# A change to a kernel

A Trainium2 kernel in Tile for eight cores. Each change is traced through the code before it is run; then its result is given, and at the end why.

## The inputs

From the reference program:

~~~python
kernel_name = 'mk_sandwich_d1_jaxref_r4_25b3a3'
~~~

The reference program's inputs, by name, type and shape, before any split over the cores:

~~~text
L0_attn_x: bfloat16 [16, 512, 256]
L0_attn_proj_local: bfloat16 [256, 256]
L0_attn_proj_global: bfloat16 [256, 256]
L0_attn_Wl_in: bfloat16 [768, 256]
L0_attn_bl_in: bfloat16 [768]
L0_attn_Wl_out: bfloat16 [256, 256]
L0_attn_bl_out: bfloat16 [256]
L0_attn_Wg_in: bfloat16 [768, 256]
L0_attn_bg_in: bfloat16 [768]
L0_attn_Wg_out: bfloat16 [256, 256]
L0_attn_bg_out: bfloat16 [256]
L0_attn_fusion_w: bfloat16 [2]
L0_attn_ln_gamma: bfloat16 [256]
L0_attn_ln_beta: bfloat16 [256]
L0_ffn_w_router: bfloat16 [256, 32]
L0_ffn_w_gate: bfloat16 [32, 256, 256]
L0_ffn_w_up: bfloat16 [32, 256, 256]
L0_ffn_w_down: bfloat16 [32, 256, 256]
~~~

## The kernel

This version passes the check below. Parts that the changes do not touch are left out, as marked.

~~~python
import numpy as np
import ml_dtypes
import concourse.bass as bass
from concourse import mybir
from concourse.libnrt import PhysicalAddress, get_dma_mask_from_physical, logical_to_physical_core_id
F32 = mybir.dt.float32
BF = mybir.dt.bfloat16
I32 = mybir.dt.int32
U32 = mybir.dt.uint32
ACT = mybir.ActivationFunctionType
OP = mybir.AluOpType
AX = mybir.AxisListType
GROUPS = [list(range(8))]
CAP = 320
SAFE = 76.0
PASS_MAX = 128.0
def input_shard_spec():
    ax = ("core_a", "core_b", "hbm")
    return {
        "L0_ffn_w_gate": (ax, None, None),
        "L0_ffn_w_up": (ax, None, None),
        "L0_ffn_w_down": (ax, None, None),
    }
def kernel(tc, ins, outs):
# ... lines 25 to 56 left out
    rows_d = [nc.dram_tensor(f"rows{w}", [256, 256], BF) for w in range(4)]
    TA = nc.dram_tensor("tokens_early", [6144, 256], BF)
    TB = nc.dram_tensor("tokens_late", [2048, 256], BF)
    Fl = nc.dram_tensor("f_local", [1280, 256], BF)
    Fa = nc.dram_tensor("f_all", [10240, 256], BF)
    FlB = nc.dram_tensor("f_local_late", [1536, 256], BF)
    FaB = nc.dram_tensor("f_all_late", [12288, 256], BF)
    with (
        tc.tile_pool(name="const", bufs=1) as cp,
        tc.tile_pool(name="work", bufs=2) as wp,
        tc.tile_pool(name="big", bufs=1) as bp,
        tc.tile_pool(name="pt", bufs=6) as ptp,
        tc.tile_pool(name="psS", bufs=2, space=bass.MemoryType.PSUM) as psS,
        tc.tile_pool(name="psO", bufs=2, space=bass.MemoryType.PSUM) as psO,
        tc.tile_pool(name="psM", bufs=1, space=bass.MemoryType.PSUM) as psM,
        tc.tile_pool(name="psQ", bufs=1, space=bass.MemoryType.PSUM) as psQ,
    ):
        def misc():
            return psM.tile([128, 512], F32, name="misc")
        def miscq():
            return psQ.tile([128, 512], F32, name="miscq")
        def miscb(shape):
            return psM.tile(shape, BF, name="misc")
        xs = cp.tile([128, 8, 256], BF, name="xs")
        xv = ins["L0_attn_x"].rearrange("b s d -> (b s) d").rearrange("(w r t p) d -> r p w t d", w=4, r=8, t=2, p=128)
        def load_x(w):
            nc.sync.dma_start(out=xs[:, 2 * w:2 * w + 2, :], in_=xv[bass.ds(pid, 1), :, w].rearrange("a p t d -> (a p) t d"))
        nc.scalar.preload_act_table_set("natural_log_exp_and_others")
        cbt = cp.tile([128, 1024], BF, name="cbt")
# ... lines 86 to 89 left out
        proj = [cp.tile([128, 2, 256], BF, name=f"proj{t}") for t in range(2)]
        win = [cp.tile([128, 6, 256], BF, name=f"win{t}") for t in range(2)]
        wout = [cp.tile([128, 2, 256], BF, name=f"wout{t}") for t in range(2)]
        binr = [cp.tile([1, 768], BF, name=f"binr{t}") for t in range(2)]
        bor = [cp.tile([1, 256], BF, name=f"bor{t}") for t in range(2)]
        def load_win(q, t):
            q.dma_start(out=win[t][:], in_=ins[f"L0_attn_W{names[t][0]}_in"].rearrange("(n p) j -> p n j", p=128))
        def load_proj(q, t):
            q.dma_start(out=proj[t][:], in_=ins[f"L0_attn_proj_{names[t]}"].rearrange("(i p) j -> p i j", p=128))
# ... lines 99 to 104 left out
        cft = cp.tile([128, 256], F32, name="cft")
        nc.gpsimd.dma_start(out=cft[:], in_=cf_d[:, :])
        fw = cp.tile([128, 2], BF, name="fw")
# ... lines 108 to 115 left out
        gam = cp.tile([128, 256], BF, name="gam")
        nc.gpsimd.dma_start(out=gam[:], in_=ins["L0_attn_ln_gamma"].rearrange("(o d) -> o d", o=1).to_broadcast([128, 256]))
        bet = cp.tile([128, 256], BF, name="bet")
        nc.gpsimd.dma_start(out=bet[:], in_=ins["L0_attn_ln_beta"].rearrange("(o d) -> o d", o=1).to_broadcast([128, 256]))
        wr = cp.tile([128, 2, 32], BF, name="wr")
        nc.sync.dma_start(out=wr[:], in_=ins["L0_ffn_w_router"].rearrange("(i p) e -> p i e", p=128))
        pct = cp.tile([128, 32], F32, name="pct")
        nc.sync.dma_start(out=pct[:], in_=pc_d[bass.ds(pid, 1)].rearrange("a p c -> (a p) c"))
        wg = cp.tile([128, 4, 2, 256], BF, name="wg")
        wu = cp.tile([128, 4, 2, 256], BF, name="wu")
        wd = cp.tile([128, 4, 2, 256], BF, name="wd")
        iotar = cp.tile([128, 128, 16], BF, name="iotar")
        ones = cp.tile([128, 128], BF, name="ones")
        nc.gpsimd.memset(ones[:], 1.0)
        onesf = cp.tile([1, 128], F32, name="onesf")
        nc.vector.memset(onesf[:], 1.0)
        land_t = cp.tile([128, 16640], BF, name="land")
        land = land_t[:, 0:16384]
        V = [land_t[:, 12288 + t * 2176:12288 + (t + 1) * 2176].rearrange("p (t h d) -> p t h d", t=8, h=16) for t in range(2)]
        Ve = cp.tile([128, 4, 16, 17], BF, name="Ve")
        for t in range(2):
            nc.gpsimd.memset(V[t][:, :, :, 16:17], 1.0)
        em1 = cp.tile([128, 2], F32, name="em1")
        zw = cp.tile([128, 512], BF, name="zw")
        nc.vector.memset(zw[:], 0.0)
        for _ in range(10):
            ps = psS.tile([128, 2, 512], F32, name="S")
            nc.tensor.matmul(ps[:, 0, :], lhsT=zw[:, 0:128], rhs=zw[:], start=True, stop=True, skip_group_check=True)
        def transp(dst, src, k=128):
            nc.tensor.transpose(dst, src, ident[0:k, 0:k])
        G = cp.tile([128, 10, 256], BF, name="G")
        hTe = cp.tile([128, 2, 1280], BF, name="hTe")
        aT = cp.tile([128, 2, 1280], BF, name="aT")
        ye = cp.tile([128, 4, 3, 256], BF, name="ye")
        def scratch(tile, off, shape):
            n = int(np.prod(shape))
            letters = "abc"[:len(shape)]
            flat = tile[:].rearrange("p x y -> p (x y)") if len(tile[:].shape) == 3 else tile[:].rearrange("p x y z -> p (x y z)")
            v = flat[:, off:off + n]
            if len(shape) == 1:
                return v
            return v.rearrange(f"p ({' '.join(letters)}) -> p {' '.join(letters)}", **{l: k for l, k in zip(letters, shape)})
        wf = [cp.tile([128, 2, 768], BF, name=f"wf{t}") for t in range(2)]
        wo_t = [cp.tile([128, 2, 256], BF, name=f"wo{t}") for t in range(2)]
        oTt = [cp.tile([128, 2, 256], BF, name=f"woT{t}") for t in range(2)]
        bcol = [cp.tile([128, 6], F32, name=f"bcol{t}") for t in range(2)]
        bvc = [cp.tile([128, 2], BF, name=f"bvc{t}") for t in range(2)]
        gmax = cp.tile([128, 2, 2], F32, name="gmax")
        def fold(ty):
            pT = scratch(hTe, 512 * ty, (2, 256))
            wT = scratch(ye, 1536 * ty, (2, 768))
            ps = psQ.tile([128, 2, 2, 128], BF, name="miscq")
# ... lines 168 to 171 left out
            ps = psS.tile([128, 2, 8, 128], BF, name="S")
# ... lines 173 to 184 left out
            for i in range(2):
                S = psS.tile([128, 2, 512], F32, name="S")
# ... lines 187 to 192 left out
        def bound(ty):
            bq = wp.tile([1, 256], BF, name="bq")
            nc.vector.tensor_scalar(out=bq[:], in0=binr[ty][:, 0:256], scalar1=0.25, scalar2=None, op0=OP.mult)
            pg = misc()
            for s in range(4):
                sl = slice(s * 128, (s + 1) * 128)
                for i in range(2):
                    nc.tensor.matmul(pg[:, sl], lhsT=wf[ty][:, i, sl], rhs=wf[ty][:, i, sl], start=(i == 0), stop=False, skip_group_check=True)
                br = bq[:, sl] if s < 2 else binr[ty][:, sl]
                nc.tensor.matmul(pg[:, sl], lhsT=br, rhs=br, start=False, stop=True, skip_group_check=True)
            yield
            gm = bp.tile([128, 4, 128], F32, name="gm")
            nc.vector.tensor_tensor(out=gm[:], in0=pg[:].rearrange("p (s d) -> p s d", s=4), in1=cbt[:, 640:768].unsqueeze(1).to_broadcast([128, 4, 128]), op=OP.mult)
            g4 = wp.tile([128, 4], F32, name="g4")
            nc.vector.tensor_reduce(out=g4[:], in_=gm[:], axis=AX.X, op=OP.add, apply_absolute_value=True)
            nc.vector.tensor_reduce(out=gmax[:, ty, :], in_=g4[:].rearrange("p (s c) -> p s c", s=2), axis=AX.X, op=OP.max)
        okc = cp.tile([128, 1], F32, name="okc")
        bad_i = cp.tile([1, 1], I32, name="bad_i")
        def bound_flag():
            g2 = wp.tile([128, 2], F32, name="g2")
            nc.vector.tensor_tensor(out=g2[:], in0=gmax[:, 0, :], in1=gmax[:, 1, :], op=OP.max)
            g2b = wp.tile([128, 2], BF, name="g2b")
            nc.vector.tensor_scalar(out=g2b[:], in0=g2[:], scalar1=1.01, scalar2=None, op0=OP.mult)
            pt = miscb([1, 2, 128])
            for s in range(2):
                transp(pt[:, s, :], g2b[:, s:s + 1])
            yield
            mq = wp.tile([1, 2], F32, name="mq")
            nc.vector.reduce_max(out=mq[:], in_=pt[:], axis=AX.X)
            pq = wp.tile([1, 2], F32, name="pq2")
            nc.vector.tensor_tensor(out=pq[:, 0:1], in0=mq[:, 0:1], in1=mq[:, 1:2], op=OP.mult)
            nc.vector.tensor_scalar(out=pq[:, 1:2], in0=pq[:, 0:1], scalar1=((SAFE - 1.0) / 257.0) ** 2, scalar2=None, op0=OP.is_le)
            nc.vector.tensor_scalar(out=bad_i[:], in0=pq[:, 1:2], scalar1=-1.0, scalar2=1.0, op0=OP.mult, op1=OP.add)
            po = misc()
            nc.tensor.matmul(po[:, 0:1], lhsT=onesf[:], rhs=pq[:, 1:2], start=True, stop=True)
            yield
            nc.vector.tensor_copy(out=okc[:], in_=po[:, 0:1])
            nc.vector.tensor_scalar(out=em1[:], in0=cft[:, 0:2], scalar1=okc[:], scalar2=None, op0=OP.mult)
        fbase = cp.tile([128, 8, 256], BF, name="fbase")
        b1_t = []
        def out_weights():
            fwf = wp.tile([128, 2], F32, name="fwf")
            fmx = wp.tile([128, 1], F32, name="fmx")
            nc.vector.reduce_max(out=fmx[:], in_=fw[:], axis=AX.X)
            nc.vector.tensor_scalar(out=fwf[:], in0=fw[:], scalar1=fmx[:], scalar2=None, op0=OP.subtract)
            fe = wp.tile([128, 2], F32, name="fe")
            fs = wp.tile([128, 1], F32, name="fs")
            nc.scalar.activation(out=fe[:], in_=fwf[:], func=ACT.Exp)
            nc.vector.reduce_sum(out=fs[:], in_=fe[:], axis=AX.X)
            nc.vector.reciprocal(out=fs[:], in_=fs[:])
            wsm = cp.tile([128, 2], F32, name="wsm")
            nc.vector.tensor_scalar(out=wsm[:], in0=fe[:], scalar1=fs[:], scalar2=None, op0=OP.mult)
            for ty in range(2):
                ps = miscb([128, 2, 2, 128])
                for j in range(2):
                    for n in range(2):
                        transp(ps[:, j, n, :], wout[ty][:, n, j * 128:(j + 1) * 128])
                yield
                nc.vector.tensor_scalar(out=oTt[ty][:].rearrange("p j (n d) -> p j n d", n=2), in0=ps[:], scalar1=wsm[:, ty:ty + 1], scalar2=None, op0=OP.mult)
                nc.vector.tensor_scalar(out=wo_t[ty][:], in0=oTt[ty][:], scalar1=okc[:], scalar2=None, op0=OP.mult)
            for ty in range(2):
                nc.vector.tensor_copy(out=bvc[ty][:], in_=bcol[ty][:, 4:6])
            ps = misc()
            for ty in range(2):
                for j in range(2):
                    nc.tensor.matmul(ps[0:1, 0:256], lhsT=bvc[ty][:, j:j + 1], rhs=oTt[ty][:, j, :], start=(ty == 0 and j == 0), stop=(ty == 1 and j == 1))
            yield
            b0 = wp.tile([1, 256], F32, name="b0")
            nc.vector.tensor_copy(out=b0[:], in_=ps[0:1, 0:256])
            for ty in range(2):
                nc.vector.scalar_tensor_tensor(out=b0[:], in0=bor[ty][:], scalar=wsm[0:1, ty:ty + 1], in1=b0[:], op0=OP.mult, op1=OP.add)
            brow = wp.tile([1, 256], BF, name="brow")
            nc.vector.tensor_copy(out=brow[:], in_=b0[:])
            ps = misc()
            nc.tensor.matmul(ps[:, 0:256], lhsT=ones[0:1, :], rhs=brow[:], start=True, stop=True)
            yield
            b1 = cp.tile([128, 256], BF, name="b1")
            nc.vector.tensor_copy(out=b1[:], in_=ps[:, 0:256])
            b1_t.append(b1)
            nc.gpsimd.tensor_copy(out=fbase[:], in_=b1[:].unsqueeze(1).to_broadcast([128, 8, 256]))
        def rsqrt_of(var_ap, n, nm, eps=1e-5):
            t = wp.tile([128, n], F32, name=nm + "e")
            r = wp.tile([128, n], F32, name=nm + "r")
            nc.scalar.activation(out=t[:], in_=var_ap, func=ACT.Ln, bias=cft[:, 3:4])
            nc.scalar.activation(out=r[:], in_=t[:], func=ACT.Exp, scale=-0.5)
            return r
        def stats2(srcs, nm):
            m = wp.tile([128, len(srcs), 2], F32, name="mv" + nm)
            for k, s in enumerate(srcs):
                st = wp.tile([128, 6], F32, name="st")
                nc.vector.bn_stats(out=st[:], in_=s)
                nc.vector.bn_aggr(out=m[:, k, :], in_=st[:])
            return m, rsqrt_of(m[:, :, 1], len(srcs), nm)
        QE = [land_t[:, t * 4096:(t + 1) * 4096].rearrange("p (c e n) -> p c e n", c=2, e=2) for t in range(2)]
        KT = [land_t[:, 8192 + t * 2048:8192 + (t + 1) * 2048].rearrange("p (c n) -> p c n", c=2) for t in range(2)]
        xn_t = {}
        def xstat(w):
            m, r = stats2([xs[:, 2 * w + k, :] for k in range(2)], "x")
            xn = cp.tile([128, 2, 256], BF, name=f"xn{w}")
            for k in range(2):
                nc.vector.tensor_scalar(out=xn[:, k, :], in0=xs[:, 2 * w + k, :], scalar1=m[:, k, 0:1], scalar2=r[:, k:k + 1], op0=OP.subtract, op1=OP.mult)
            xn_t[w] = xn
        def xln_t(w, ps=None):
            xn = xn_t[w]
            if ps is None:
                ps = psQ.tile([128, 2, 2, 128], BF, name="miscq")
            for c in range(2):
                for k in range(2):
                    transp(ps[:, c, k, :], xn[:, k, c * 128:(c + 1) * 128])
            return ps
        def xln_c(ps, act, xT=None):
            if xT is None:
                xT = wp.tile([128, 2, 256], BF, name="xT")[:]
            (nc.scalar.copy if act else nc.vector.tensor_copy)(out=xT.rearrange("p c (k d) -> p c k d", k=2), in_=ps[:])
            return xT
        def xln(w):
            return xln_c(xln_t(w), False)
        def proj_q(ty, xT, off):
            ps = miscq()
            for c in range(2):
                for i in range(2):
                    nc.tensor.matmul(ps[:, c * 256:(c + 1) * 256], lhsT=wf[ty][:, i, off + c * 128:off + (c + 1) * 128], rhs=xT[:, i, :], start=(i == 0), stop=(i == 1), skip_group_check=True)
            return ps
        def proj_v(ty, xT):
            ps = miscq()
            for k in range(2):
                for i in range(2):
                    nc.tensor.matmul(ps[:, k * 256:(k + 1) * 256], lhsT=xT[:, i, k * 128:(k + 1) * 128], rhs=wf[ty][:, i, 512:768], start=(i == 0), stop=(i == 1), skip_group_check=True)
            return ps
        def put_q(w, ty, ps):
            ws = slice(w * 256, (w + 1) * 256)
            qb = wp.tile([128, 2, 256], BF, name="qb")
            nc.vector.tensor_tensor(out=qb[:], in0=ps[:].rearrange("p (c d) -> p c d", c=2), in1=bcol[ty][:, 0:2].unsqueeze(2).to_broadcast([128, 2, 256]), op=OP.add)
            em = cft if w == 0 else em1
            for e in range(2):
                nc.vector.tensor_scalar(out=QE[ty][:, :, e, ws], in0=qb[:], scalar1=em[:, e:e + 1], scalar2=None, op0=OP.mult)
        def put_k(w, ty, ps):
            ws = slice(w * 256, (w + 1) * 256)
            for c in range(2):
                nc.scalar.activation(out=KT[ty][:, c, ws], in_=ps[:, c * 256:(c + 1) * 256], func=ACT.Identity, bias=bcol[ty][:, 2 + c:3 + c])
        def put_v(w, ty, ps):
            o = V[ty][:, 2 * w:2 * w + 2, :, 0:16]
            i = ps[:].rearrange("p (k h d) -> p k h d", k=2, h=16)
            if ty == 0:
                nc.vector.tensor_copy(out=o, in_=i)
            else:
                nc.scalar.copy(out=o, in_=i)
                nc.gpsimd.tensor_scalar(out=Ve[:, w], in0=V[1][:, 2 * w + 1], scalar1=float(np.e), scalar2=None, op0=OP.mult)
        def qkv(w):
            ps = xln_t(w)
            yield
            xT = xln_c(ps, True)
            yield
            ps = proj_q(0, xT, 0)
            yield
            put_q(w, 0, ps)
            ps = proj_q(0, xT, 256)
            yield
            put_k(w, 0, ps)
            yield
            ps = proj_v(0, xT)
            yield
            put_v(w, 0, ps)
            ps = proj_q(1, xT, 0)
            yield
            put_q(w, 1, ps)
            ps = proj_q(1, xT, 256)
            yield
            put_k(w, 1, ps)
            yield
            ps = proj_v(1, xT)
            yield
            put_v(w, 1, ps)
        def qkv_first(xT, ty):
            put_q(0, ty, proj_q(ty, xT, 0))
            put_k(0, ty, proj_q(ty, xT, 256))
            put_v(0, ty, proj_v(ty, xT))
        ON = cp.tile([128, 8, 2, 256], BF, name="ON")
        def normalize_g(po, g, c):
            pv = po[:].rearrange("p (f h) d -> p f h d", f=2)
            rc = wp.tile([128, 2, 8, 1], F32, name="rc")
            nc.vector.reciprocal(out=rc[:], in_=pv[:, :, :, 16:17])
            nc.vector.tensor_tensor(out=ON[:, 2 * g:2 * g + 2, 1, c * 128:(c + 1) * 128].rearrange("p f (h d) -> p f h d", h=8), in0=pv[:, :, :, 0:16], in1=rc[:].to_broadcast([128, 2, 8, 16]), op=OP.mult)
        def normalize(po, t, ty):
            rc = wp.tile([128, 16, 1], F32, name="rc")
            nc.vector.reciprocal(out=rc[:], in_=po[:, :, 16:17])
            nc.vector.tensor_tensor(out=ON[:, t, ty, :].rearrange("p (h d) -> p h d", h=16), in0=po[:, :, 0:16], in1=rc[:].to_broadcast([128, 16, 16]), op=OP.mult)
        def expo(S):
            P = ptp.tile([128, 2, 512], BF, name="P")
            nc.scalar.activation(out=P[:], in_=S[:], func=ACT.Exp)
            return P
        def local_unit(t, a):
            ts_ = slice(t * 128, (t + 1) * 128)
            S = psS.tile([128, 2, 512], F32, name="S")
            for c in range(2):
                for jj in range(2):
                    j = 2 * a + jj
                    pr = slice(32 * j, 32 * j + 32)
                    nc.tensor.matmul(S[:, jj, c * 256:(c + 1) * 256], lhsT=KT[0][pr, c, ts_], rhs=QE[0][pr, c, :, ts_], start=True, stop=True, skip_group_check=True)
            return expo(S)
        def local_mask(P):
            Pv = P[:].rearrange("p j (n q) -> p (j n) q", n=4)
            nc.vector.tensor_tensor(out=Pv, in0=Pv, in1=cbt[:, 512:640].unsqueeze(1).to_broadcast([128, 8, 128]), op=OP.mult)
        def local_pv(t, a, P, po):
            for jj in range(2):
                for c in range(2):
                    for e in range(2):
                        h = 8 * c + 2 * (2 * a + jj) + e
                        nc.tensor.matmul(po[:, h, :], lhsT=P[:, jj, c * 256 + e * 128:c * 256 + (e + 1) * 128], rhs=V[0][:, t, h, :], start=True, stop=True, skip_group_check=True)
        def global_unit(g, c, a, kt):
            qs = slice(g * 256, (g + 1) * 256)
            ks = slice(g * 256 + kt * 128, g * 256 + (kt + 1) * 128)
            S = psS.tile([128, 2, 512], F32, name="S")
            for jj in range(2):
                j = 2 * a + jj
                pr = slice(32 * j, 32 * j + 32)
                nc.tensor.matmul(S[:, jj, :], lhsT=KT[1][pr, c, ks], rhs=QE[1][pr, c, :, qs], start=True, stop=True, skip_group_check=True)
            P = expo(S)
            Pv = P[:].rearrange("p j (e h q) -> p (j e) h q", e=2, h=2)[:, :, kt, :]
            nc.gpsimd.tensor_tensor(out=Pv, in0=Pv, in1=cbt[:, 512:640].unsqueeze(1).to_broadcast([128, 4, 128]), op=OP.mult)
            return P
        def global_pv(g, c, a, Ps, po):
            for hf in range(2):
                for jj in range(2):
                    for e in range(2):
                        h = 8 * c + 2 * (2 * a + jj) + e
                        for kt in range(2):
                            vv = Ve[:, g, h, :] if (hf == 0 and kt == 1) else V[1][:, 2 * g + kt, h, :]
                            nc.tensor.matmul(po[:, hf * 8 + h - 8 * c, :], lhsT=Ps[kt][:, jj, e * 256 + hf * 128:e * 256 + (hf + 1) * 128], rhs=vv, start=(kt == 0), stop=(kt == 1), skip_group_check=True)
        def exact_attention():
# ... lines 423 to 428 left out
            for w in range(4):
                xT = xln_c(xln_t(w, miscb([128, 2, 2, 128])), False, scratch(aT, 0, (2, 256)))
                ONs = scratch(ye, 2048, (2, 2, 256))
                for ty in range(2):
                    ps = misc()
                    for c in range(2):
                        for i in range(2):
                            nc.tensor.matmul(ps[:, c * 256:(c + 1) * 256], lhsT=wf[ty][:, i, c * 128:(c + 1) * 128], rhs=xT[:, i, :], start=(i == 0), stop=(i == 1), skip_group_check=True)
                    qs_ = scratch(G, 512, (2, 256))
                    nc.vector.tensor_tensor(out=qs_, in0=ps[:].rearrange("p (c d) -> p c d", c=2), in1=bcol[ty][:, 0:2].unsqueeze(2).to_broadcast([128, 2, 256]), op=OP.add)
# ... lines 439 to 442 left out
                    for c in range(2):
                        for i in range(2):
                            nc.tensor.matmul(ps[:, c * 256:(c + 1) * 256], lhsT=wf[ty][:, i, 256 + c * 128:256 + (c + 1) * 128], rhs=xT[:, i, :], start=(i == 0), stop=(i == 1), skip_group_check=True)
                    kt_ = scratch(G, 1536, (2, 256))
                    nc.vector.tensor_tensor(out=kt_, in0=ps[:].rearrange("p (c d) -> p c d", c=2), in1=bcol[ty][:, 2:4].unsqueeze(2).to_broadcast([128, 2, 256]), op=OP.add)
                    ps = misc()
                    for k in range(2):
                        for i in range(2):
                            nc.tensor.matmul(ps[:, k * 256:(k + 1) * 256], lhsT=xT[:, i, k * 128:(k + 1) * 128], rhs=wf[ty][:, i, 512:768], start=(i == 0), stop=(i == 1), skip_group_check=True)
                    v_ = scratch(G, 1024, (2, 256))
                    nc.vector.tensor_copy(out=v_, in_=ps[:].rearrange("p (k d) -> p k d", k=2))
                    for qt in range(2):
                        kts = [qt] if ty == 0 else [0, 1]
                        k0, n = kts[0] * 128, 128 * len(kts)
                        for c in range(2):
                            for a in range(2):
                                S = psS.tile([128, 2, 512], F32, name="S")
# ... lines 460 to 468 left out
                                nmx = bp.tile([128, 2, 2], F32, name="nmx")
                                nc.vector.tensor_reduce(out=nmx[:], in_=Sv[:, :, :, 0:n], axis=AX.X, op=OP.max, negate=True)
                                sums = bp.tile([128, 4], F32, name="sums_")
# ... lines 472 to 478 left out
                                PT = scratch(hTe, 0, (4, 2, 128))
# ... lines 480 to 485 left out
                                rcs = bp.tile([128, 4], F32, name="rcs")
# ... lines 487 to 500 left out
        x1a = cp.tile([128, 8, 256], F32, name="x1a")
        ha = cp.tile([128, 8, 256], BF, name="ha")
        gate = cp.tile([128, 8], F32, name="gate")
        shift = cp.tile([128, 8], F32, name="shift")
        idf = cp.tile([128, 8], F32, name="idf")
        idsf = cp.tile([128, 4, 16], BF, name="idsf")
        every_t, idb_t, last = {}, {}, {}
        def post(w):
            t0 = 2 * w
            def pm(shape, dt):
                return (psM if w < 3 else psS).tile(shape, dt, name="misc" if w < 3 else "S")
            ps = pm([128, 2, 4, 128], BF)
            for k in range(2):
                for ty in range(2):
                    for c in range(2):
                        transp(ps[:, k, ty * 2 + c, :], ON[:, t0 + k, ty, c * 128:(c + 1) * 128])
            yield
            OT = bp.tile([128, 2, 4, 128], BF, name="OT")
            nc.vector.tensor_copy(out=OT[:], in_=ps[:])
            f = pm([128, 512], F32)
            for k in range(2):
                fk = f[:, k * 256:(k + 1) * 256]
                for ty in range(2):
                    for c in range(2):
                        nc.tensor.matmul(fk, lhsT=OT[:, k, ty * 2 + c, :], rhs=wo_t[ty][:, c, :], start=(ty == 0 and c == 0), stop=False, skip_group_check=True)
                nc.tensor.matmul(fk, lhsT=ident, rhs=fbase[:, t0 + k, :], start=False, stop=True, skip_group_check=True)
            yield
            m, r = stats2([f[:, k * 256:(k + 1) * 256] for k in range(2)], "lnA")
            z2 = bp.tile([128, 2, 256], F32, name="z2")
            z3 = wp.tile([128, 2, 256], BF, name="z3")
            for k in range(2):
                nc.vector.scalar_tensor_tensor(out=z2[:, k, :], in0=f[:, k * 256:(k + 1) * 256], scalar=m[:, k, 0:1], in1=gam[:], op0=OP.subtract, op1=OP.mult)
            yield
            for k in range(2):
                nc.vector.scalar_tensor_tensor(out=z3[:, k, :], in0=z2[:, k, :], scalar=r[:, k:k + 1], in1=bet[:], op0=OP.mult, op1=OP.add)
            yield
            m, r = stats2([z3[:, k, :] for k in range(2)], "lnB")
            yield
            nc.vector.scalar_tensor_tensor(out=shift[:, t0:t0 + 2], in0=m[:, :, 0], scalar=-1.0, in1=r[:], op0=OP.mult, op1=OP.mult)
            for k in range(2):
                nc.vector.scalar_tensor_tensor(out=x1a[:, t0 + k, :], in0=z3[:, k, :], scalar=r[:, k:k + 1], in1=xs[:, t0 + k, :], op0=OP.mult, op1=OP.add)
            yield
            m, r = stats2([x1a[:, t0 + k, :] for k in range(2)], "lnC")
            yield
            for k in range(2):
                nc.vector.tensor_scalar(out=ha[:, t0 + k, :], in0=x1a[:, t0 + k, :], scalar1=m[:, k, 0:1], scalar2=r[:, k:k + 1], op0=OP.subtract, op1=OP.mult)
            nc.sync.dma_start(out=rows_d[w][:, :].rearrange("(t p) d -> p t d", p=128), in_=ha[:, t0:t0 + 2, :])
            ps = pm([128, 2, 2, 128], BF)
            for k in range(2):
                for c in range(2):
                    transp(ps[:, k, c, :], ha[:, t0 + k, c * 128:(c + 1) * 128])
            hT = wp.tile([128, 2, 2, 128], BF, name="hTr")
            yield
            nc.scalar.copy(out=hT[:], in_=ps[:])
            lg = pm([128, 512], F32)
            for k in range(2):
                for c in range(2):
                    nc.tensor.matmul(lg[:, k * 32:k * 32 + 32], lhsT=hT[:, k, c, :], rhs=wr[:, c, :], start=(c == 0), stop=(c == 1), skip_group_check=True)
            yield
            ls = wp.tile([128, 2, 32], F32, name="ls")
            nc.vector.tensor_copy(out=ls[:], in_=lg[:, 0:64].rearrange("p (k e) -> p k e", k=2))
            mx = wp.tile([128, 2, 8], F32, name="mx")
            mi = wp.tile([128, 2, 8], U32, name="mi")
            for k in range(2):
                nc.vector.max(out=mx[:, k, :], in_=ls[:, k, :])
                nc.vector.max_index(out=mi[:, k, :], in_max=mx[:, k, :], in_values=ls[:, k, :])
            idb = cp.tile([128, 2], BF, name=f"idb{w}")
            nc.vector.tensor_copy(out=idb[:], in_=mi[:, :, 0])
            pi = pm([2, 128], BF)
            transp(pi[:], idb[:])
            yield
            mine = wp.tile([2, 128], BF, name="mine")
            nc.vector.tensor_copy(out=mine[:], in_=pi[:])
            every = cp.tile([2, 8, 128], BF, name=f"every{w}")
# ... lines 575 to 584 left out
            nm = wp.tile([128, 2], F32, name="nm")
            nc.vector.tensor_scalar(out=nm[:], in0=mx[:, :, 0], scalar1=-1.0, scalar2=None, op0=OP.mult)
            ex = bp.tile([128, 2, 32], F32, name="ex")
            se = wp.tile([128, 2], F32, name="se")
            for k in range(2):
                last["act"] = nc.scalar.activation(out=ex[:, k, :], in_=ls[:, k, :], func=ACT.Exp, bias=nm[:, k:k + 1], accum_out=se[:, k:k + 1])
            nc.vector.reciprocal(out=gate[:, t0:t0 + 2], in_=se[:])
        cum4 = cp.tile([128, 4], F32, name="cum4")
        gacc = cp.tile([128, 2, 10], F32, name="gacc")
        def step_ids(w):
            nc.vector.tensor_copy(out=idf[:, 2 * w:2 * w + 2], in_=idb_t[w][:])
            pe = psQ.tile([128, 8, 2], BF, name="miscq")
            for r8 in range(8):
                transp(pe[:, r8, :], every_t[w][:, r8, :], k=2)
            nc.vector.tensor_copy(out=idsf[:, w, :].rearrange("p (r t) -> p r t", r=8), in_=pe[:])
            oh = wp.tile([128, 16, 4], BF, name="oh4")
            nc.vector.tensor_tensor(out=oh[:], in0=idsf[:, w, :].unsqueeze(2).to_broadcast([128, 16, 4]), in1=pct[:, 0:4].unsqueeze(1).to_broadcast([128, 16, 4]), op=OP.is_equal)
            return oh
        def ranks(oh, ppv, base):
            nc.tensor.matmul(ppv, lhsT=incl, rhs=oh[:], start=True, stop=False, skip_group_check=True)
            if base is not None:
                nc.tensor.matmul(ppv, lhsT=ones[:], rhs=base[:].unsqueeze(1).to_broadcast([128, 16, 4]), start=False, stop=False, skip_group_check=True)
            for t in range(15):
                nc.tensor.matmul(ppv[:, t + 1:16, :], lhsT=ones[:], rhs=oh[:, t:t + 1, :].to_broadcast([128, 15 - t, 4]), start=False, stop=(t == 14), skip_group_check=True)
        def one_hot(lof):
            A = bp.tile([128, 128, 16], BF, name="A")
            for q in range(4):
                qs4 = slice(32 * q, 32 * q + 32)
                nc.vector.tensor_tensor(out=A[:, qs4, :], in0=lof.unsqueeze(1).to_broadcast([128, 32, 16]), in1=iotar[:, qs4, :], op=OP.is_equal)
            return A
        def counts_bf():
            cbf = wp.tile([128, 4], BF, name="cbf")
            nc.vector.tensor_copy(out=cbf[:], in_=cum4[:])
            return cbf
        def route_own(w):
# ... lines 620 to 623 left out
            sm = wp.tile([128, 4], F32, name="sm4")
# ... lines 625 to 629 left out
            v = wp.tile([128, 16, 4], F32, name="v4")
            nc.vector.scalar_tensor_tensor(out=v[:], in0=ppv, scalar=float(CAP), in1=oh[:], op0=OP.is_le, op1=OP.mult)
            s4 = wp.tile([128, 16, 4], F32, name="s4")
            nc.vector.tensor_tensor(out=s4[:], in0=ppv, in1=cft[:, 52:56].unsqueeze(1).to_broadcast([128, 16, 4]), op=OP.add)
            nc.vector.tensor_tensor(out=s4[:], in0=s4[:], in1=v[:], op=OP.mult)
            zs = wp.tile([128, 16], F32, name="zs")
            nc.vector.reduce_sum(out=zs[:], in_=s4[:], axis=AX.X)
            si = wp.tile([128, 16], I32, name="si")
            nc.vector.tensor_scalar(out=si[:], in0=zs[:], scalar1=-5000.0, scalar2=None, op0=OP.add)
            hi = wp.tile([128, 16], I32, name="hi")
            nc.vector.tensor_scalar(out=hi[:], in0=si[:], scalar1=7, scalar2=None, op0=OP.arith_shift_right)
            lo = wp.tile([128, 16], I32, name="lo")
            nc.vector.tensor_scalar(out=lo[:], in0=si[:], scalar1=127, scalar2=None, op0=OP.bitwise_and)
            lof = wp.tile([128, 16], BF, name="lof")
            nc.vector.tensor_copy(out=lof[:], in_=lo[:])
            hif = wp.tile([128, 16], F32, name="hif")
            nc.vector.tensor_copy(out=hif[:], in_=hi[:])
            A = one_hot(lof[:])
            m1 = bp.tile([128, 16, 10], F32, name="m1")
            nc.vector.tensor_tensor(out=m1[:], in0=hif[:].unsqueeze(2).to_broadcast([128, 16, 10]), in1=cft[:, 40:50].unsqueeze(1).to_broadcast([128, 16, 10]), op=OP.is_equal)
            VV = bp.tile([128, 16, 2, 10], BF, name="VV")
# ... lines 651 to 660 left out
        def to_index(src, n, nm):
            gi = cp.tile([128, n], F32, name="gi" + nm)
            gidx = cp.tile([128, n], I32, name="gidx" + nm)
            nc.vector.scalar_tensor_tensor(out=gi[:], in0=src[:, 0, :], scalar=128.0, in1=src[:, 1, :], op0=OP.mult, op1=OP.add)
            nc.vector.tensor_copy(out=gidx[:], in_=gi[:])
            return gidx
        zl = cp.tile([128, 16], F32, name="zl")
        VL = cp.tile([128, 16, 2, 4], BF, name="VL")
        def route_late():
# ... lines 670 to 676 left out
            rem = wp.tile([128, 4], F32, name="rem4")
            nc.vector.tensor_scalar(out=rem[:], in0=pc4, scalar1=-1.0, scalar2=float(CAP), op0=OP.mult, op1=OP.add)
            v = wp.tile([128, 16, 4], F32, name="v4")
            nc.vector.tensor_tensor(out=v[:], in0=ppv, in1=rem[:].unsqueeze(1).to_broadcast([128, 16, 4]), op=OP.is_le)
            s4 = wp.tile([128, 16, 4], F32, name="s4")
# ... lines 682 to 686 left out
        def late_index(j):
            lof = wp.tile([128, 16], BF, name="lof")
            nc.vector.tensor_scalar(out=lof[:], in0=zl[:], scalar1=-1.0 - 128.0 * j, scalar2=None, op0=OP.add)
            A = one_hot(lof[:])
            pM = miscq()
            pMv = pM[:, 0:8].rearrange("p (a b) -> p a b", a=2)
            for t in range(16):
                nc.tensor.matmul(pMv, lhsT=A[:, :, t], rhs=VL[:, t, :, :], start=(t == 0), stop=(t == 15), skip_group_check=True)
            gl = wp.tile([128, 2, 4], F32, name="gl")
            nc.vector.tensor_copy(out=gl[:], in_=pMv)
            return to_index(gl, 4, f"l{j}")
        ohs = cp.tile([128, 4, 32, 16], BF, name="ohs")
        pctb = cp.tile([128, 16], BF, name="pctb")
        nc.gpsimd.tensor_copy(out=pctb[:], in_=pct[:, 16:32])
        sidx = cp.tile([128, 8], I32, name="sidx")
        bad2_i = cp.tile([1, 1], I32, name="bad2_i")
        def route_home(w):
            oh = ohs[:, w]
            nc.vector.tensor_tensor(out=oh, in0=idsf[:, w, :].unsqueeze(1).to_broadcast([128, 32, 16]), in1=iotar[:, 0:32, :], op=OP.is_equal)
            om = bp.tile([128, 32, 16], BF, name="om")
            nc.vector.tensor_tensor(out=om[:], in0=oh, in1=pctb[:].unsqueeze(1).to_broadcast([128, 32, 16]), op=OP.mult)
            io = idf[:, 2 * w:2 * w + 2]
            oho = wp.tile([128, 2, 32], BF, name="oho")
# ... lines 710 to 725 left out
            pr = bp.tile([128, 2, 32], F32, name="pr")
            nc.vector.tensor_tensor(out=pr[:], in0=ppv, in1=oho[:], op=OP.mult)
            po = wp.tile([128, 2], F32, name="posv")
            nc.vector.reduce_sum(out=po[:], in_=pr[:], axis=AX.X)
            ii = wp.tile([128, 2], I32, name="ii")
            nc.vector.tensor_copy(out=ii[:], in_=io)
            i3 = wp.tile([128, 2], I32, name="i3")
            nc.vector.tensor_scalar(out=i3[:], in0=ii[:], scalar1=3, scalar2=None, op0=OP.bitwise_and)
            i4 = wp.tile([128, 2], I32, name="i4")
            nc.vector.tensor_scalar(out=i4[:], in0=ii[:], scalar1=2, scalar2=None, op0=OP.arith_shift_right)
            n = CAP if w < 3 else 128
            f3 = wp.tile([128, 2], F32, name="f3")
            nc.vector.tensor_scalar(out=f3[:], in0=i3[:], scalar1=8.0 * n, scalar2=(-1.0 if w < 3 else 0.0), op0=OP.mult, op1=OP.add)
            f4 = wp.tile([128, 2], F32, name="f4")
            nc.vector.scalar_tensor_tensor(out=f4[:], in0=i4[:], scalar=float(n), in1=f3[:], op0=OP.mult, op1=OP.add)
            tot = po
            if w == 3:
                cn = wp.tile([128, 64], F32, name="cn")
                nc.vector.tensor_copy(out=cn[:], in_=pp[:, 64:128])
                nc.vector.tensor_tensor(out=pr[:], in0=oho[:], in1=cn[:, 0:32].unsqueeze(1).to_broadcast([128, 2, 32]), op=OP.mult)
                cc_ = wp.tile([128, 2], F32, name="cc_")
                nc.vector.reduce_sum(out=cc_[:], in_=pr[:], axis=AX.X)
                tot = wp.tile([128, 2], F32, name="tot")
                nc.vector.tensor_tensor(out=tot[:], in0=cc_[:], in1=po[:], op=OP.add)
                rm = wp.tile([1, 32], F32, name="rm")
                nc.vector.tensor_scalar(out=rm[:], in0=cn[0:1, 0:32], scalar1=-1.0, scalar2=float(CAP), op0=OP.mult, op1=OP.add)
                nc.vector.tensor_tensor(out=rm[:], in0=rm[:], in1=cn[0:1, 32:64], op=OP.min)
                mxn = wp.tile([1, 1], F32, name="mxn")
                nc.vector.reduce_max(out=mxn[:], in_=rm[:], axis=AX.X)
                nc.vector.tensor_scalar(out=bad2_i[:], in0=mxn[:], scalar1=PASS_MAX, scalar2=None, op0=OP.is_gt)
                r1 = wp.tile([128, 2], I32, name="r1")
                nc.vector.tensor_scalar(out=r1[:], in0=po[:], scalar1=-1.0, scalar2=None, op0=OP.add)
                rj = wp.tile([128, 2], I32, name="rj")
                nc.vector.tensor_scalar(out=rj[:], in0=r1[:], scalar1=7, scalar2=None, op0=OP.arith_shift_right)
                rl = wp.tile([128, 2], I32, name="rl")
# ... lines 761 to 765 left out
            rej = wp.tile([128, 2], F32, name="rej")
            nc.vector.tensor_scalar(out=rej[:], in0=tot[:], scalar1=float(CAP), scalar2=100000.0, op0=OP.is_gt, op1=OP.mult)
            nc.vector.tensor_tensor(out=sidx[:, 2 * w:2 * w + 2], in0=f4[:], in1=rej[:], op=OP.add)
        def early_pass(gidx):
            done = 0
            def gather(b):
                nc.gpsimd.indirect_dma_start(out=G[:, b, :], out_offset=None, in_=TA[:, :], in_offset=bass.IndirectOffsetOnAxis(ap=gidx[:, b:b + 1], axis=0))
                ps = miscb([128, 2, 128])
                for c in range(2):
                    transp(ps[:, c, :], G[:, b, c * 128:(c + 1) * 128])
                nc.scalar.copy(out=hTe[:, :, b * 128:(b + 1) * 128], in_=ps[:])
            def ffn(e):
                es = slice(e * CAP, (e + 1) * CAP)
                for f in range(2):
                    S = psS.tile([128, 2, 512], F32, name="S")
# ... lines 781 to 783 left out
                    sg = wp.tile([128, CAP], BF, name="sg")
                    nc.scalar.activation(out=sg[:], in_=S[:, 0, 0:CAP], func=ACT.Silu)
                    nc.vector.tensor_tensor(out=aT[:, f, es], in0=sg[:], in1=S[:, 1, 0:CAP], op=OP.mult)
                for j in range(3):
                    n = min(128, CAP - j * 128)
                    py = psO.tile([128, 256], F32, name="po")
# ... lines 790 to 808 left out
        GL = scratch(win[0], 0, (4, 256))
# ... lines 810 to 812 left out
        def late_pass(j):
            gidx = late_index(j)
            fas = [FaB[j * 4096 + e * 1024:j * 4096 + (e + 1) * 1024, :].rearrange("a b -> (a b)") for e in range(4)]
            with tc.collective(replica_groups=GROUPS, shared_outs=fas, sems=4) as fcc:
                for e in range(4):
# ... lines 818 to 823 left out
                    S = psS.tile([128, 2, 512], F32, name="S")
# ... lines 825 to 828 left out
                    sg = wp.tile([128, 256], BF, name="sgl")
                    nc.scalar.activation(out=sg[:], in_=S[:, 0, 0:256], func=ACT.Silu)
                    nc.vector.tensor_tensor(out=aL[:, :, es], in0=sg[:].rearrange("p (f n) -> p f n", f=2), in1=S[:, 1, 0:256].rearrange("p (f n) -> p f n", f=2), op=OP.mult)
                    py = psO.tile([128, 256], F32, name="po")
# ... lines 833 to 839 left out
        ob = cp.tile([128, 8, 256], BF, name="ob")
        def home(t):
            src, n = (Fa, 10240) if t < 6 else (FaB, 12288)
            nc.gpsimd.indirect_dma_start(out=yg[:, t, :], out_offset=None, in_=src[:, :], in_offset=bass.IndirectOffsetOnAxis(ap=sidx[:, t:t + 1], axis=0), bounds_check=n - 1, oob_is_err=False)
        def finalize(t):
            h2 = wp.tile([128, 256], F32, name="h2")
            nc.vector.scalar_tensor_tensor(out=h2[:], in0=yg[:, t, :], scalar=gate[:, t:t + 1], in1=ha[:, t, :], op0=OP.mult, op1=OP.add)
            m, r = stats2([h2[:]], "lnE")
            o2 = wp.tile([128, 256], F32, name="o2")
            nb = wp.tile([128, 1], F32, name="nb")
            nc.vector.scalar_tensor_tensor(out=nb[:], in0=m[:, 0, 0:1], scalar=r[:], in1=shift[:, t:t + 1], op0=OP.mult, op1=OP.subtract)
            nc.vector.tensor_scalar(out=o2[:], in0=h2[:], scalar1=r[:], scalar2=nb[:], op0=OP.mult, op1=OP.subtract)
            nc.vector.tensor_tensor(out=ob[:, t, :], in0=o2[:], in1=x1a[:, t, :], op=OP.add)
        outv = out.rearrange("b s d -> (b s) d").rearrange("(w r t p) d -> w p r t d", w=4, r=8, t=2, p=128)
        landv = land.rearrange("p (w r t d) -> p w r t d", w=4, r=8, t=2)
        def send(cc, w):
            nc.scalar.dma_start(out=outv[w][:, 0], in_=ob[:, 2 * w:2 * w + 2, :])
        def exchange(cc, ws):
            for arm in tc.SwitchCoreId([mybir.EngineType.Pool]):
                rank = arm.logical % 8
                phys = [logical_to_physical_core_id(arm.logical - rank + r, arm.pa.node_id, trn_type="TRN2") for r in range(8)]
# ... lines 861 to 877 left out
        yg = cp.tile([128, 8, 256], BF, name="yg")
        for t, n in ((wg, "gate"), (wu, "up"), (wd, "down")):
            nc.sync.dma_start(out=t[:], in_=ins[f"L0_ffn_w_{n}"].rearrange("e (i p) f -> p e i f", p=128))
        nc.sync.dma_start(out=iotar[:].rearrange("p s t -> p (s t)"), in_=io_d[:, :])
        nc.gpsimd.memset(yg[:], 0.0)
        def guard():
            for _ in bound(0):
                yield
            for _ in bound(1):
                yield
            yield from bound_flag()
            yield from out_weights()
        units = []
        for w in range(4):
            for c in range(2):
                for a in range(2):
                    units += [("l", w, 2 * w + c, a), ("g", w, c, a, 0), ("g", w, c, a, 1)]
        Ps, pv_done, st = {}, {}, {}
        def flush(k):
            u, P = units[k], Ps.pop(k)
            if u[0] == "l":
                if u[3] == 0:
                    st["po"] = psO.tile([128, 16, 17], F32, name="po")
                po = st["po"]
                local_pv(u[2], u[3], P, po)
                return (lambda: normalize(po, u[2], 0)) if u[3] == 1 else None
            _, w, c, a, kt = u
            if kt == 0:
                st["P0"] = P
                return None
            if a == 0:
                st["pog"] = psO.tile([128, 16, 17], F32, name="po")
            po = st["pog"]
            global_pv(w, c, a, [st["P0"], P], po)
            return (lambda: normalize_g(po, w, c)) if a == 1 else None
        LAG = 3
        active = []
        start = {0: [guard()], 1: [qkv(1)], 11: [qkv(2)], 23: [qkv(3)], 15: [post(0)], 27: [post(1)], 39: [post(2)]}
        def slot(k, norm):
            if k < 48:
                u = units[k]
                Ps[k] = local_unit(u[2], u[3]) if u[0] == "l" else global_unit(*u[1:])
            if 0 < k <= 48 and units[k - 1][0] == "l":
                local_mask(Ps[k - 1])
            if norm:
                norm()
            norm = flush(k - LAG) if k >= LAG else None
            active.extend(start.get(k, []))
            for g in list(active):
                if next(g, "end") == "end":
                    active.remove(g)
            return norm
        ordered = {mybir.EngineType.PE, mybir.EngineType.Activation, mybir.EngineType.DVE}
        norm = None
        with tc.manual_schedule(engines=ordered):
            for k in range(15):
                norm = slot(k, norm)
        bad = nc.values_load(bad_i[:], min_val=0, max_val=1)
        with tc.If(bad == 1):
            exact_attention()
        with tc.manual_schedule(engines=ordered):
            for k in range(15, 48 + LAG):
                norm = slot(k, norm)
            norm()
        for g in active:
            for _ in g:
                pass
        for _ in post(3):
            pass
        with tc.issue_after(last["act"].ins):
# ... lines 948 to 980 left out
~~~

## The check

Each version is built for the chip and then run in the instruction-level simulator with its race detector on. The run must end, and the outputs must be finite and agree with the reference within bounds. A version can fail by a data race, a semaphore race, a deadlock, NaN or inf, wrong values, a read of memory that it has not written, or a refusal by the build. The simulator fills memory that was never written with NaN and refuses most reads of bytes that still belong to an earlier tile. Tile gives a tile its slot at its first write; tiles of one tag take their slots in the order in which the code first writes them, while other ready work may be reordered; a deadlock over slots is found when the kernel is built.

## Change 1, to the kernel above

~~~diff
--- before.py
+++ after.py
@@ -339,30 +339,27 @@
                 nc.scalar.copy(out=o, in_=i)
                 nc.gpsimd.tensor_scalar(out=Ve[:, w], in0=V[1][:, 2 * w + 1], scalar1=float(np.e), scalar2=None, op0=OP.mult)
         def qkv(w):
+            yield
             ps = xln_t(w)
             yield
             xT = xln_c(ps, True)
             yield
-            ps = proj_q(0, xT, 0)
-            yield
-            put_q(w, 0, ps)
-            ps = proj_q(0, xT, 256)
-            yield
-            put_k(w, 0, ps)
-            yield
-            ps = proj_v(0, xT)
-            yield
-            put_v(w, 0, ps)
-            ps = proj_q(1, xT, 0)
-            yield
-            put_q(w, 1, ps)
-            ps = proj_q(1, xT, 256)
-            yield
-            put_k(w, 1, ps)
-            yield
-            ps = proj_v(1, xT)
-            yield
-            put_v(w, 1, ps)
+            yield
+            for ty in range(2):
+                yield
+                ps = proj_q(ty, xT, 0)
+                yield
+                put_q(w, ty, ps)
+                yield
+                ps = proj_q(ty, xT, 256)
+                yield
+                put_k(w, ty, ps)
+                yield
+                yield
+                yield
+                ps = proj_v(ty, xT)
+                yield
+                put_v(w, ty, ps)
         def qkv_first(xT, ty):
             put_q(0, ty, proj_q(ty, xT, 0))
             put_k(0, ty, proj_q(ty, xT, 256))
@@ -506,6 +503,7 @@
         idsf = cp.tile([128, 4, 16], BF, name="idsf")
         every_t, idb_t, last = {}, {}, {}
         def post(w):
+            yield
             t0 = 2 * w
             def pm(shape, dt):
                 return (psM if w < 3 else psS).tile(shape, dt, name="misc" if w < 3 else "S")
@@ -517,6 +515,9 @@
             yield
             OT = bp.tile([128, 2, 4, 128], BF, name="OT")
             nc.vector.tensor_copy(out=OT[:], in_=ps[:])
+            yield
+            yield
+            yield
             f = pm([128, 512], F32)
             for k in range(2):
                 fk = f[:, k * 256:(k + 1) * 256]
@@ -531,20 +532,24 @@
             for k in range(2):
                 nc.vector.scalar_tensor_tensor(out=z2[:, k, :], in0=f[:, k * 256:(k + 1) * 256], scalar=m[:, k, 0:1], in1=gam[:], op0=OP.subtract, op1=OP.mult)
             yield
+            yield
             for k in range(2):
                 nc.vector.scalar_tensor_tensor(out=z3[:, k, :], in0=z2[:, k, :], scalar=r[:, k:k + 1], in1=bet[:], op0=OP.mult, op1=OP.add)
-            yield
             m, r = stats2([z3[:, k, :] for k in range(2)], "lnB")
             yield
+            yield
             nc.vector.scalar_tensor_tensor(out=shift[:, t0:t0 + 2], in0=m[:, :, 0], scalar=-1.0, in1=r[:], op0=OP.mult, op1=OP.mult)
             for k in range(2):
                 nc.vector.scalar_tensor_tensor(out=x1a[:, t0 + k, :], in0=z3[:, k, :], scalar=r[:, k:k + 1], in1=xs[:, t0 + k, :], op0=OP.mult, op1=OP.add)
-            yield
             m, r = stats2([x1a[:, t0 + k, :] for k in range(2)], "lnC")
+            yield
             yield
             for k in range(2):
                 nc.vector.tensor_scalar(out=ha[:, t0 + k, :], in0=x1a[:, t0 + k, :], scalar1=m[:, k, 0:1], scalar2=r[:, k:k + 1], op0=OP.subtract, op1=OP.mult)
             nc.sync.dma_start(out=rows_d[w][:, :].rearrange("(t p) d -> p t d", p=128), in_=ha[:, t0:t0 + 2, :])
+            yield
+            yield
+            yield
             ps = pm([128, 2, 2, 128], BF)
             for k in range(2):
                 for c in range(2):
@@ -552,6 +557,9 @@
             hT = wp.tile([128, 2, 2, 128], BF, name="hTr")
             yield
             nc.scalar.copy(out=hT[:], in_=ps[:])
+            yield
+            yield
+            yield
             lg = pm([128, 512], F32)
             for k in range(2):
                 for c in range(2):
@@ -566,6 +574,9 @@
                 nc.vector.max_index(out=mi[:, k, :], in_max=mx[:, k, :], in_values=ls[:, k, :])
             idb = cp.tile([128, 2], BF, name=f"idb{w}")
             nc.vector.tensor_copy(out=idb[:], in_=mi[:, :, 0])
+            yield
+            yield
+            yield
             pi = pm([2, 128], BF)
             transp(pi[:], idb[:])
             yield
@@ -881,12 +892,17 @@
         nc.sync.dma_start(out=iotar[:].rearrange("p s t -> p (s t)"), in_=io_d[:, :])
         nc.gpsimd.memset(yg[:], 0.0)
         def guard():
-            for _ in bound(0):
-                yield
-            for _ in bound(1):
-                yield
-            yield from bound_flag()
-            yield from out_weights()
+            def parts():
+                yield from bound(0)
+                yield
+                yield from bound(1)
+                yield
+                yield from bound_flag()
+                yield from out_weights()
+            yield
+            for _ in parts():
+                yield
+                yield
         units = []
         for w in range(4):
             for c in range(2):
@@ -912,8 +928,13 @@
             return (lambda: normalize_g(po, w, c)) if a == 1 else None
         LAG = 3
         active = []
-        start = {0: [guard()], 1: [qkv(1)], 11: [qkv(2)], 23: [qkv(3)], 15: [post(0)], 27: [post(1)], 39: [post(2)]}
+        start = {0: [guard()], 4: [qkv(1)], 15: [qkv(2), post(0)], 26: [qkv(3)], 27: [post(1)], 39: [post(2)]}
+        def resume():
+            for g in list(active):
+                if next(g, "end") == "end":
+                    active.remove(g)
         def slot(k, norm):
+            active.extend(start.get(k, []))
             if k < 48:
                 u = units[k]
                 Ps[k] = local_unit(u[2], u[3]) if u[0] == "l" else global_unit(*u[1:])
@@ -921,13 +942,11 @@
                 local_mask(Ps[k - 1])
             if norm:
                 norm()
+            resume()
             norm = flush(k - LAG) if k >= LAG else None
-            active.extend(start.get(k, []))
-            for g in list(active):
-                if next(g, "end") == "end":
-                    active.remove(g)
+            resume()
             return norm
-        ordered = {mybir.EngineType.PE, mybir.EngineType.Activation, mybir.EngineType.DVE}
+        ordered = {mybir.EngineType.PE, mybir.EngineType.DVE}
         norm = None
         with tc.manual_schedule(engines=ordered):
             for k in range(15):
~~~

### Trace

**Step 1. The diff, hunk by hunk.**
- `qkv`: adds a leading `yield`, loops over `ty`, spreads `proj_q`, `put_q`, `put_k`, `proj_v`, `put_v`. Touches tag `miscq` (psQ, one slot), `xT`, `qb`, QE, KT, V, Ve, and the read of `em1`.
- `post`: adds yields, joins `z3` with lnB statistics and `x1a` with lnC statistics. Touches tag `misc` (psM, one slot), `OT`, `z2`, `z3`, `hTr`, `ls`, `mx`.
- `guard`: a first `yield`, then two yields per part. Touches `misc`, `gmax`, `bad_i`, `okc`, `em1`, `wo_t`, `fbase`.
- `start`: qkv(1) at 4, qkv(2) and post(0) at 15, qkv(3) at 26, post(1) at 27, post(2) at 39.
- `slot`: generators enter at the slot's start; `resume()` runs twice, around `flush`.
- `ordered` loses Activation.

**Step 2. Timetable of the guard.** Slot k gives resumes 2k+1 and 2k+2. Resume 1 is the empty yield. Parts then run on even resumes:
- 2 and 4: bound(0) matmuls, then reduction.
- 6 and 8: bound(1).
- 10: transposes of `g2b`.
- 12: `bad_i` and `po`.
- 14: `okc`, `em1`, first `wout` transposes.
- 16, 18, 20: output weights, `brow`.
- 22: `b1`, `fbase`, end.

Resume 12 is slot 5 and resume 22 is slot 10. `bad = nc.values_load(bad_i[:]...)` comes after slot 14, so `bad_i` is written before it. `b1_t.append(b1)` also precedes the `If`.

**Step 3. Does qkv(1) read `em1` before it is written?** `em = cft if w == 0 else em1` makes `put_q(1, 0)` the first reader. qkv(1) enters in slot 4, whose first resume is global 9. Its own resumes are:
- 1: empty.
- 2: `xln_t`.
- 3: `xln_c`.
- 4 and 5: empty.
- 6: `proj_q`.
- 7: `put_q`.

Resume 7 is global 15, the first of slot 7. The line `nc.vector.tensor_scalar(out=em1[:], ...)` runs at global 14, the second of slot 6. The write precedes the read by one resume, and both are on VectorE in program order under `ordered`, with Tile tracking the dependence. The margin is thin but it holds.

**Step 4. Do QE, KT and V exist when units read them?** The rest of a qkv runs:
- 8: key projection; 9: `put_k`; 12: `proj_v`; 13: `put_v`.
- For ty=1: 14 `proj_q`, 15 `put_q`, 16 key projection, 17 `put_k`, 20 `proj_v`, 21 `put_v` and end.

First trip, w=1: resume 9 is slot 8, and unit 12 `("l",1,2,0)` issues in slot 12. Resume 17 is global 25, slot 12, and unit 13 `("g",1,0,0,0)` issues in slot 13. Resume 21 is slot 14; the first global flush reading V[1] and Ve is unit 14's, in slot 17.

Middle, w=2, entering at 15: resume 17 is slot 23, and unit 25 is slot 25. Resume 21 is slot 25; flush(26) is slot 29.

Last, w=3, entering at 26: resume 17 is slot 34 against unit 37; resume 21 is slot 36 against flush(38) at slot 41. Local values come earlier, at resume 13. Every reader follows its writer.

**Step 5. Is `miscq`, with one slot, ever claimed while its holder is still to be read?** Within a qkv, each projection is read at the next resume that does work: 6 by 7, 8 by 9, 12 by 13, 14 by 15, 16 by 17, 20 by 21. The `xln_t` tile of resume 2 is read at 3. Between qkvs, qkv(1) ends in slot 14, qkv(2) in slot 25 and qkv(3) in slot 36, while the next ones enter at 15 and 26. No two overlap, and nothing is open in psQ across the `If`.

**Step 6. The same question for `misc`.** The guard's tiles are read before its next one is written: in resume 12, `reduce_max(out=mq...)` reads `pt` ahead of `po`; in resume 14 `okc` reads `po` ahead of the next `miscb`. The guard ends in slot 10, and post(0) enters at 15.

The printed post steps are:
- 2: transposes; 3: `OT`; 6: `f`; 7: lnA and `z2`; 9: `z3` and lnB; 11: `x1a` and lnC; 13: `ha`.
- 16: transposes; 17: `hT` copy; 20: `lg`; 21: `ls`, `idb`; 24: `pi`; 25: `mine` to the end.

post(0) resume 25 is the first of slot 27. post(1) enters there, with an empty resume first and its transposes in the second. So `mine` reads `pi` before post(1) takes the slot. Part of post is left out after `every`; no printed line there takes `misc`. post(1) likewise ends in the first resume of slot 39, ahead of post(2)'s transposes.

**Step 7. Does post read ON before normalization?** flush(11) in slot 14 returns `normalize_g` for w=0, and `norm()` in slot 15 runs before either `resume()`. The transposes come at the second. For w=1, flush(23) is slot 26 and its norm slot 27; for w=2, flush(35) is slot 38 and its norm slot 39. All are closed by `if norm:` standing above `resume()`. `wo_t` is complete by slot 9 and `fbase` by slot 10, against `f` at slot 17.

**Step 8. The tail.** The last slot is 50, where post(2) reaches resume 24, writing `pi`. Resume 25 remains and is run by `for g in active:` after the manual block. post(3) follows with psS tiles, so it does not contend for psM. `norm()` after the loop normalizes unit 47 before post(3).

**Step 9. Other slots.** `OT` and `z2` have one slot, but posts run one after another. lnA's `r` lives from 7 to 9, lnB's from 9 to 11, lnC's from 11 to 13, within two slots. `hTr` is written at 17 and read at 20. `xT` lives through one qkv and has two slots. `po` in psO: `norm()` still precedes `flush` in a slot, so the oldest tile has been read when a third is first written. P has at most five live tiles of six.

**Step 10. Can dropping Activation from `ordered` make a cycle or a race?** ScalarE instructions may now move among each other. Steps 5 to 9 show that each slot is released in program order before its next first write, so program order itself is an executable order with PE and DVE fixed. Tiles first written by ScalarE (`P`, `lnAe`, `hTr`) still take slots in code order, so a moved instruction cannot steal one. Data edges between engines are Tile's, which issues all semaphores. Before the printed `issue_after`, `last["act"]` is last set by post(3), outside the manual blocks, so that `issue_after` keeps its anchor; the lines under it are left out.

**Step 11. Legality and names.** No new operand or engine appears. `resume` closes over `active`, defined above it. Iterating `list(active)` permits the removal. PSUM is still read only by VectorE and ScalarE.

**Step 12. Weighing.** No fault emerges from the printed lines. The riskiest new access is the read of `em1` in `put_q(1, 0)`, one resume after its write, closed by the count in step 3; next is the `pi` handover in slot 27, closed in step 6. The left-out part of post and the freer ScalarE order leave some doubt. The forecast is a pass.

Verdict before the run: it passes the check (chance of passing: 88 in 100).

### Result

The version passed the check.

## Why change 1 passed

A near version read memory that it had not written, or went out of bounds:

~~~text
concourse.bass_interp.WorkerFailure: Worker process crashed during simulation: 1 (exit code 1), 2 (exit code 1), 3 (exit code 1), 4 (exit code 1), 5 (exit code 1), 6 (exit code 1), 7 (exit code 1), 8 (exit code 1)
Worker 1 raised RuntimeError: Attempt to read data for sbuf tensor em1_177 (id: 32) accessed memory that's uninitialized
(The other workers' errors are in this exception's `raised`, and on stderr.)
~~~

From that version to this one:

~~~diff
--- before.py
+++ after.py
@@ -929,5 +929,5 @@
         LAG = 3
         active = []
-        start = {0: [guard()], 3: [qkv(1)], 13: [qkv(2)], 24: [qkv(3)], 15: [post(0)], 27: [post(1)], 39: [post(2)]}
+        start = {0: [guard()], 4: [qkv(1)], 15: [qkv(2), post(0)], 26: [qkv(3)], 27: [post(1)], 39: [post(2)]}
         def resume():
             for g in list(active):
~~~

The tightest place is `em1`. `put_q` takes `em = cft if w == 0 else em1`, so `put_q(1, 0, ps)` is its first reader. The writer is `bound_flag`, in `nc.vector.tensor_scalar(out=em1[:], ...)`.

Slot k makes resumes 2k+1 and 2k+2. The guard spends resume 1 on its bare `yield` and then runs a part at every even resume. The last part of `bound_flag`, which writes `em1`, is the seventh, at resume 14 (slot 6).

In this version `4: [qkv(1)]` gives that generator its first resume at 9. `put_q(1, 0, ps)` is its seventh, at 15, one after the write. Both are VectorE instructions and `ordered` still holds `mybir.EngineType.DVE`, so the code's order stands.

The near version differs in the `start` line alone. `3: [qkv(1)]` makes the first resume 7 and `put_q(1, 0, ps)` resume 13, one before the write. Its message names that tensor: "Attempt to read data for sbuf tensor em1_177 (id: 32) accessed memory that's uninitialized". The rule comes from the message and the check. The printed `start` entry keeps it satisfied by a single resume.

The other two entries that differ, the starts of qkv(2) and qkv(3), put their reads of `em1` well after its write in either version. In this one the qkv generators end in slots 14, 25 and 36, the next ones enter in slots 15 and 26, and they never overlap on the one `miscq` slot.

On a chip. No chip run of this version is shown, and a pass in the simulator leaves that open.

The trace in hindsight. Step 3 decided it: the write at resume 14, the read at 15, and the remark that the margin is thin. The near run failed at exactly that pair when the start moved back by one slot. Step 12 ranked the same read as the riskiest.

The recount gives the same ends for the qkv generators, the same handover of `pi` in slot 27, and the same place for post(2) after slot 50, resume 24.

The result settles, for this check, the two doubts left in step 12: ScalarE outside `ordered`, and the left-out part of `post`. Step 6 rested partly on those left-out lines.

To carry over. When work is spread over generators by moving yields and start slots, number the resumes of writer and first reader across generators, and check that the tile's write comes first. Here one start slot decided between a pass and an uninitialized read of `em1`.
